# A change to a kernel

A Trainium2 kernel in raw Bass. Each change is traced through the code before it is run; then its result is given, and at the end why.

## The inputs

From the reference program:

~~~python
kernel_name = 'mk_adaln_ffn_d1_seqx_r4_737d5c'
~~~

The reference program's inputs, by name, type and shape:

~~~text
x: float32 [8, 256, 512]
cond_2048: float32 [8, 512]
L0_cond_W_emb: float32 [512, 1024]
L0_cond_b_emb: float32 [1024]
L0_cond_g_norm: float32 [512]
L0_cond_W_qkv: float32 [512, 1536]
L0_cond_g_q: float32 [32]
L0_cond_g_k: float32 [32]
L0_cond_W_out: float32 [512, 512]
L0_ffn_down_w: float32 [512, 256]
L0_ffn_down_b: float32 [256]
L0_ffn_up_w: float32 [256, 512]
L0_ffn_up_b: float32 [512]
L0_ffn_router_w: float32 [512, 8]
L0_ffn_router_b: float32 [8]
L0_ffn_shared_w1: float32 [256, 256]
L0_ffn_shared_b1: float32 [256]
L0_ffn_shared_w2: float32 [256, 256]
L0_ffn_shared_b2: float32 [256]
L0_ffn_core_w: float32 [512, 512]
L0_ffn_core_b: float32 [512]
L0_ffn_e0_w1: float32 [256, 256]
L0_ffn_e0_b1: float32 [256]
L0_ffn_e0_w2: float32 [256, 256]
L0_ffn_e0_b2: float32 [256]
L0_ffn_e1_w1: float32 [256, 512]
L0_ffn_e1_b1: float32 [512]
L0_ffn_e1_w2: float32 [512, 256]
L0_ffn_e1_b2: float32 [256]
L0_ffn_e2_w1: float32 [256, 768]
L0_ffn_e2_b1: float32 [768]
L0_ffn_e2_w2: float32 [768, 256]
L0_ffn_e2_b2: float32 [256]
L0_ffn_e3_w1: float32 [256, 1024]
L0_ffn_e3_b1: float32 [1024]
L0_ffn_e3_w2: float32 [1024, 256]
L0_ffn_e3_b2: float32 [256]
L0_ffn_e4_w1: float32 [256, 256]
L0_ffn_e4_b1: float32 [256]
L0_ffn_e4_w2: float32 [256, 256]
L0_ffn_e4_b2: float32 [256]
L0_ffn_e5_w1: float32 [256, 512]
L0_ffn_e5_b1: float32 [512]
L0_ffn_e5_w2: float32 [512, 256]
L0_ffn_e5_b2: float32 [256]
L0_ffn_e6_w1: float32 [256, 768]
L0_ffn_e6_b1: float32 [768]
L0_ffn_e6_w2: float32 [768, 256]
L0_ffn_e6_b2: float32 [256]
L0_ffn_e7_w1: float32 [256, 1024]
L0_ffn_e7_b1: float32 [1024]
L0_ffn_e7_w2: float32 [1024, 256]
L0_ffn_e7_b2: float32 [256]
~~~

## The kernel

This version passes the check below. Parts that the changes do not touch are left out, as marked.

~~~python
from contextlib import ExitStack
import concourse.bass as bass
from concourse import mybir
ALU = mybir.AluOpType
ACT = mybir.ActivationFunctionType
AX = mybir.AxisListType
F32 = mybir.dt.float32
F32R = mybir.dt.float32r
BF16 = mybir.dt.bfloat16
I32 = mybir.dt.int32
U32 = mybir.dt.uint32
P = 128
HID = [256, 512, 768, 1024, 256, 512, 768, 1024]
HEADS = 16
# ... lines 15 to 19 left out
        self.sem, self.count = sem, 0
    def inc(self, ins, by=1):
# ... lines 22 to 24 left out
def adaln_moe_program(nc, a, out):
    x, cond = a["x"], a["cond"]
    NB, SEQ, D = x.shape
    L = a["up_w"].shape[0]
    E = len(HID)
    NT = NB * SEQ // P
    TB = SEQ // P
    KC = D // P
    LC = L // P
    DH = D // HEADS
    HG = 4
    LAG = 6
    NG = HEADS // HG
# ... lines 38 to 41 left out
    NEB = B0[E]
# ... lines 43 to 51 left out
    QW = 3 * DH
    assert SEQ == 256 and D == 512 and L == 256 and DH == 32 and TB == 2
    xt_dram = x.rearrange("b (t p) d -> p (b t) d", p=P)
# ... lines 55 to 58 left out
    NHALF = 2 * (NEB + 2)
    split_dram = nc.dram_tensor("split_scratch", [P, NHALF, 2, UNIT], F32).ap()
    with ExitStack() as top:
        def sbt(name, shape, dt=F32, ctx=top):
            return ctx.enter_context(nc.sbuf_tensor(name, shape, dt))
        def sem(name):
            return top.enter_context(nc.semaphore(name))
        bank = {n: top.enter_context(nc.psum_tensor("ps_" + n, [P, 512], F32))
                for n in ("mm", "t0", "t1", "s0", "s1", "a0", "a1", "pv")}
        b_t, b_s, b_a = (bank["t0"], bank["t1"]), (bank["s0"], bank["s1"]), (bank["a0"], bank["a1"])
        b_mm, b_pv = bank["mm"], bank["pv"]
        resid = sbt("resid", [P, NT, D])
        ident = sbt("ident", [P, P])
# ... lines 72 to 82 left out
        before = sbt("before", [P, P], BF16)
# ... lines 84 to 88 left out
        EARLY = 6
        SHARED_SLOT = EARLY - 1
        early = sbt("early", [P, EARLY * 4 * LC * BLK], F32R)
        ring_early = early[:].rearrange("p (r w s n) -> p r w s n", r=EARLY, w=2, s=2)
        d_misc, d_ws, d_early, d_we = sem("d_misc"), sem("d_ws"), sem("d_early"), [sem(f"d_we{e}") for e in range(E)]
# ... lines 94 to 97 left out
        def load_gh(eng, buf, q):
            for s in range(2):
                eng.dma_start(buf[:, s, :].rearrange("p (b n) -> p b n", b=QB).bitcast(F32),
                              ght_dram[:, q * QB:(q + 1) * QB, s, :]).then_inc(d_gh[q % 2], 16)
        ght_early = xt_or_ght[:].rearrange("p (s n) -> p s n", s=2)
        def load_slot(eng, ring_slot, k, done):
            eng.dma_start(ring_slot.rearrange("p w s n -> p (w s n)").bitcast(F32),
                          split_dram[:, 2 * k + 2:2 * k + 4, :, :].rearrange("p w s n -> p (w s n)")).then_inc(done, 16)
# ... lines 106 to 117 left out
            def step(ins):
                dve.wait_ge(v_step.sem, v_step.inc(ins))
# ... lines 120 to 137 left out
        with ExitStack() as ph:
            def sb(name, shape, dt=F32):
                return sbt(name, shape, dt, ph)
# ... lines 141 to 143 left out
            assert 2 * KC * 3 * D == EARLY * 4 * LC * BLK
            w_out = pair("w_out", [P, KC, D])
            w_core = pair("w_core", [P, KC, D])
            LE = L + E
# ... lines 148 to 157 stand in the diff
            v_tok = v_rows[:, :, 0:HEADS * VW].rearrange("p t (h w) -> p t h w", w=VW)
            o_tok = xs[:].rearrange("p (t d) -> p t d", d=D)
            top8 = sb("top8", [P, TB, 8])
            idx8 = sb("idx8", [P, TB, 8], U32)
# ... lines 162 to 168 stand in the diff
            rs_b = sb("rs_b", [P, 4 * HEADS])
# ... lines 170 to 173 left out
            condT = sb("condT", [P, KC, NB])
# ... lines 175 to 178 left out
            gqk = sb("gqk", [P, DH])
            gk_b = sb("gk_b", [P, DH])
            down_bias = sb("down_bias", [P, L])
            router_bias = sb("router_bias", [P, E])
# ... lines 183 to 206 stand in the diff
            p_const = sem("p_const")
# ... lines 208 to 221 stand in the diff
            e_yT, a_yhi, v_ylo, a_gy, a_gyhi, v_gylo = (
                sem("e_yT"), sem("a_yhi"), sem("v_ylo"), sem("a_gy"), sem("a_gyhi"), sem("v_gylo"))
            e_down, v_h, a_gh, v_logits = sem("e_down"), sem("v_h"), sem("a_gh"), sem("v_logits")
# ... lines 225 to 231 stand in the diff
            halves += [up_rows[:, c, :] for c in range(LC)]
            assert len(halves) == NHALF
            HALF_STEPS = [()] + [(1, 4, 7, 10, 13, 16, 19)] + [(1, 3, 6, 8, 11, 13, 16, 19)] * 2 + [(1, 4, 7, 10, 13, 16, 19)] * (NB - 5) + [()]
            half_at = {}
# ... lines 236 to 251 left out
            NPART = len(parts)
            down_bank = b_a[0], b_pv
            def chunk_bank(b, n):
                return (b_mm, b_pv, b_t[0], b_a[0], b_s[0], b_s[1])[n] if b == 0 else b_mm
            def stage_of(n):
                return stage[n]
            W_QKV_PARTS, W_OUT_PARTS, W_CORE_PARTS, W_DOWN_PARTS = KC, KC + 1, KC + 2, KC + 3
# ... lines 259 to 265 stand in the diff
                    sp.dma_start(emb_stage[c], a["w_emb"].rearrange("(c p) n -> p c n", p=P)[:, c, :]).then_inc(d_wemb[c], 16)
# ... lines 267 to 274 left out
                def load_part(n):
                    src, _, size = parts[n]
                    if n >= KC:
                        sp.wait_ge(v_wsplit.sem, (1, 3, 4)[n - KC])
                    dst = stage_of(n)[:, 0:size]
                    if len(src.shape) == 3:
                        dst = dst.rearrange("p (c n) -> p c n", c=KC)
                    sp.dma_start(dst, src).then_inc(d_w[n % KC], 16)
                def load_x(b):
                    sp.dma_start(resid[:, b * TB:(b + 1) * TB, :], xt_dram[:, b * TB:(b + 1) * TB, :]).then_inc(d_x[b], 16)
                sp.dma_start(cond_row[:], cond).then_inc(d_cond, 16)
                load_x(0)
                for c in range(KC):
                    load_emb(c)
# ... lines 289 to 300 left out
                def load_half(u):
                    if u >= 2:
                        sp.wait_ge(v_half, u - 1)
                    sp.dma_start(half_src[:, u % 2, :], halves[u]).then_inc(d_half[u % 2], 16)
# ... lines 305 to 314 stand in the diff
                load_half(1)
                sp.dma_start(b1_col[:], a["e_b1"]).then_inc(d_misc, 16)
                sp.dma_start(sb1_col[:], a["s_b1"]).then_inc(d_misc, 16)
                sp.wait_ge(p_const, P_ZEROS)
# ... lines 319 to 340 stand in the diff
            @block.gpsimd
            def _(pool):
                pc.inc(pool.memset(ident[:], 0.0))
                pool.wait_ge(p_const, 1)
# ... lines 345 to 348 left out
                pool.wait_ge(p_const, 4)
                pc.inc(pool.affine_select(out=before[:], in_=ones[:], compare_op=ALU.is_gt, fill=0.0,
                                          base=0, pattern=[[1, P]], channel_multiplier=-1))
                pc.inc(pool.iota(iota_e[:], pattern=[[1, E + 1]], base=0, channel_multiplier=0,
# ... lines 353 to 359 stand in the diff
                    pool.tensor_tensor(resid[:, i, :], resid[:, i, :], bias_out[:, 0, :], ALU.add).then_inc(p_bias, 1)
                def between(b, n):
                    if n == 0 and b == 0:
                        pool.wait_ge(d_bias, 32)
                        pool.tensor_tensor(bias_out[:, 0, :], bias_out[:, 0, :], bias_out[:, 1, :], ALU.add).then_inc(p_bias, 1)
                        pool.wait_ge(p_bias, 1)
# ... lines 366 to 368 left out
                        bias(b * TB + n)
# ... lines 370 to 389 stand in the diff
                    if b >= 2:
# ... lines 391 to 393 left out
                scatter(pool, NB - 2)
            @block.scalar
            def _(act):
                def row_squares(b):
                    act.wait_ge(d_x[b], 16)
                    for t in range(TB):
                        i = b * TB + t
                        if i >= 2:
                            act.wait_ge(a_ssx, i - 1)
                        act.activation(junk[:, i % 2, :], resid[:, i, :], ACT.Square,
                                       accum_out=ssx[:, i:i + 1]).then_inc(a_ssx, 1)
# ... lines 405 to 411 stand in the diff
                    for c in range(KC):
                        src = (b_t[1], b_a[1])[c // 2][:, (c % 2) * SEQ:(c % 2 + 1) * SEQ]
# ... lines 414 to 417 left out
                        act.activation(xs[:, c * SEQ:(c + 1) * SEQ], src, ACT.Identity,
                                       bias=aff_shift[:, c, b:b + 1], scale=aff_scale[:, c, b:b + 1]).then_inc(a_xaff, 1)
# ... lines 420 to 433 stand in the diff
                def squares(n):
                    if n >= 2:
# ... lines 436 to 448 stand in the diff
                    a_table.inc(act.activation(table_in[:], ident[0:1, 0:1], func))
                def exp(b, h):
                    act.wait_ge(e_ST, HEADS * b + h + 1)
                    act.activation(att[:, h % 4, :], b_a[h % 2][:], ACT.Exp).then_inc(a_exp, 1)
                def half_hi(u):
                    act.wait_ge(d_half[u % 2], 16 * (u // 2 + 1))
                    if stored_before_half(u):
# ... lines 456 to 465 stand in the diff
                row_squares(1)
                row_squares(2)
                split_hi(W_QKV_PARTS)
                act.wait_ge(v_wsplit.sem, W_QKV_PARTS)
# ... lines 470 to 472 left out
                act.wait_ge(p_const, P_VONES)
# ... lines 474 to 486 stand in the diff
                            select_heads(b)
# ... lines 488 to 493 left out
                        if b == 0 and s == LAG:
# ... lines 495 to 509 stand in the diff
                        act.wait_ge(e_yT, 2 * b + i + 1)
                        act.activation(yT[0][:, i, :], b_s[i][:], ACT.Copy).then_inc(a_yhi, 1)
                    for i in range(2):
                        act.wait_ge(v_ylo, 2 * b + i + 1)
                        act.activation(gy_f[:, i, :], b_s[i][:], ACT.Gelu).then_inc(a_gy, 1)
                    for i in range(2):
                        act.wait_ge(a_gy, 2 * b + i + 1)
# ... lines 517 to 522 stand in the diff
                    if b + 2 < NB:
# ... lines 524 to 527 left out
                    if stored_before_ght(b):
                        act.wait_ge(d_split, 16 * stored_before_ght(b))
                    else:
                        act.wait_ge(a_ssx, NT)
                    act.activation(half_split[:, 0, :], b_a[0][:], ACT.Copy).then_inc(a_ghT, 1)
            @block.vector
            def _(dve):
                def step(ins):
                    dve.wait_ge(v_step.sem, v_step.inc(ins))
# ... lines 537 to 564 left out
                def scale_x(b):
                    for t in range(TB):
                        i = b * TB + t
                        dve.tensor_scalar(xs[:, t * D:(t + 1) * D], resid[:, i, :], rx[:, i:i + 1], None,
                                          ALU.mult).then_inc(v_xs, 1)
                def split_x(b):
                    dve.wait_ge(a_xaff, KC * (b + 1))
# ... lines 572 to 574 left out
                    dve.tensor_tensor(lo, xs[:], hi.bitcast(F32), ALU.subtract).then_inc(v_xT, 1)
                def sum_squares(b, n):
                    if b == 0:
                        dve.wait_ge(a_sq, n + 1)
                    else:
                        dve.wait_ge(p_sq, 4 * (b - 1) + n + 1)
                    dve.tensor_reduce(ss[:, n, :], sq[:, n % 2, :].rearrange("p (h d) -> p h d", d=DH),
                                      AX.X, ALU.add).then_inc(v_ss, 1)
                def head_norms(b):
                    dve.wait_ge(v_ss, 4 * (b + 1))
                    if b == 0:
                        dve.wait_ge(a_mm, 4)
                    flat = lambda t: t[:].rearrange("p n h -> p (n h)")
                    rsqrt(flat(rs), rs_b[:], flat(ss), DH)
# ... lines 589 to 601 stand in the diff
                    for t in range(TB):
# ... lines 603 to 621 left out
                def norm(b, g):
                    dve.wait_ge(e_PV, NG * b + g + 1)
                    pv = b_pv[:].rearrange("p (t n) -> p t n", t=TB)[:, :, 0:HG * VW].rearrange("p t (j w) -> p t j w", w=VW)
                    dve.reciprocal(rden[:], pv[:, :, :, DH]).then_inc(v_rden, 1)
                    dve.wait_ge(v_rden, NG * b + g + 1)
                    for t in range(TB):
                        o = o_tok[:, t, g * HG * DH:(g + 1) * HG * DH].rearrange("p (j d) -> p j d", d=DH)
                        dve.tensor_tensor(o, pv[:, t, :, 0:DH], rden[:, t, :].unsqueeze(2).to_broadcast([P, HG, DH]),
                                          ALU.mult).then_inc(v_norm, 1)
                def half_lo(u):
                    dve.wait_ge(a_half, u + 1)
                    dve.tensor_tensor(half_split[:, 1, :], half_src[:, u % 2, :], half_split[:, 0, :].bitcast(F32),
                                      ALU.subtract).then_inc(v_half, 1)
                def row_max(b, h):
# ... lines 636 to 650 stand in the diff
                gn = gnorm_col[:].unsqueeze(2).to_broadcast([P, KC, NB])
                dve.scalar_tensor_tensor(out=aff_scale[:], in0=aff_scale[:], scalar=1.0, in1=gn,
                                         op0=ALU.add, op1=ALU.mult).then_inc(v_ada, 1)
# ... lines 654 to 657 left out
                dve.wait_ge(d_rows, 16 * ROWS)
# ... lines 659 to 665 stand in the diff
                split_lo(W_QKV_PARTS)
                for n in range(4):
# ... lines 668 to 680 stand in the diff
                            g = s // HG - 1
                            dve.wait_ge(e_mT, NG * b + g + 1)
                            for i in range(g % 2 * HG, (g % 2 + 1) * HG, 2):
                                dve.tensor_scalar(stacks[QW:QW + HG, i:i + 2, 0:SEQ],
                                                  b_t[1][0:HG, 0:SEQ].unsqueeze(1).to_broadcast([HG, 2, SEQ]),
                                                  -1.0, None, ALU.mult).then_inc(v_mrow, 1)
# ... lines 687 to 708 left out
                        if s >= HG and s % HG == 0 and s <= HEADS and b + 1 < NB:
                            sum_squares(b + 1, s // HG - 1)
                        if (b, s - 1) in half_at:
                            half_lo(half_at[b, s - 1])
# ... lines 713 to 731 stand in the diff
                            dve.wait_ge(d_slots, 64 * b)
                        else:
                            dve.wait_ge(d_yzero, 32)
                        dve.tensor_tensor(gh_tok[:, t, :], down_bank[t][:, 0:L], down_bias[:], ALU.add).then_inc(v_h, 1)
                    for t in range(TB):
                        dve.tensor_tensor(logits[:, b * TB + t, :], down_bank[t][:, L:LE], router_bias[:], ALU.add).then_inc(v_logits, 1)
# ... lines 738 to 741 left out
                    dve.wait_ge(p_bias, 1 + TB * (b + 1))
                    for t in range(TB):
                        dve.wait_ge(e_core, TB * b + t + 1)
                        dve.tensor_tensor(resid[:, b * TB + t, :], resid[:, b * TB + t, :], b_s[t][:], ALU.add).then_inc(v_core, 1)
                        if t == 0:
                            dve.wait_ge(a_ghT, b + 1)
                            dve.tensor_tensor(half_split[:, 1, :], b_a[0][:], half_split[:, 0, :].bitcast(F32),
                                              ALU.subtract).then_inc(v_ghT, 1)
            @block.tensor
            def _(pe):
# ... lines 752 to 767 left out
                CHUNKS = [(0, 0), (0, 1), (1, 0), (1, 1), (0, 2), (1, 2)]
                def qkv(b, n, c):
                    t, part = CHUNKS[n]
                    if c == 0:
                        if n == 0:
                            pe.wait_ge(v_xT, 2 * (b + 1))
                        if b >= 1:
                            pe.wait_ge(a_mm, 6 * b + n)
                    if b == 0 and n == 0:
                        pe.wait_ge(v_wsplit.sem, c + 1)
                    mm = three(chunk_bank(b, n)[:], [w[:, c, t * P:(t + 1) * P] for w in xt],
# ... lines 779 to 822 stand in the diff
                def scores_T(b, h):
                    g, j = h // HG, h % HG
                    if h == 0:
                        pe.wait_ge(a_sel, b + 1)
                    if j % 2 == 0:
                        pe.wait_ge(v_mrow, 2 * (NG * b + g) + j // 2 + 1)
                    if h >= 2:
                        pe.wait_ge(a_exp, HEADS * b + h - 1)
                    else:
                        if b >= 1:
                            pe.wait_ge(v_ghT, b)
                        pe.wait_ge(a_xaff, KC * min(b + 2, NB))
                    st = stacks[0:QW + HG, h % 8, :]
# ... lines 836 to 838 left out
                    mm.then_inc(e_ST, 1)
                def values(b, h):
                    g, j = h // HG, h % HG
                    pe.wait_ge(a_exp, HEADS * b + h + 1)
                    if j == 0:
                        if g >= 1:
                            pe.wait_ge(v_norm, 2 * (NG * b + g))
                        else:
                            pe.wait_ge(a_mm, 6 * b + 6)
# ... lines 848 to 850 left out
                    for t in range(TB):
                        for k in range(TB):
                            o = t * L + j * VW
                            mm = pe.matmul(b_pv[:, o:o + PVW], att[:, h % 4, k * SEQ + t * P:k * SEQ + (t + 1) * P],
                                           v_rows[:, k, h * VW:h * VW + PVW], start=k == 0, stop=k == TB - 1)
# ... lines 856 to 862 stand in the diff
                        if half == 1 and b + 1 < NB:
                            qkv(b + 1, 4, 0)
                        for c in (2 * half, 2 * half + 1):
# ... lines 866 to 871 left out
                def y_T(b):
                    pe.wait_ge(v_oT, 2 * (b + 1))
                    if b == 0:
                        pe.wait_ge(v_wsplit.sem, W_OUT_PARTS)
# ... lines 876 to 882 left out
                def down(b):
                    pe.wait_ge(a_yhi, 2 * (b + 1))
                    pe.wait_ge(v_ylo, 2 * (b + 1))
                    if b == 0:
                        pe.wait_ge(v_wsplit.sem, W_DOWN_PARTS)
                    pe.wait_ge(a_exp, HEADS * (b + 1))
                    for t in range(TB):
# ... lines 890 to 894 left out
                        mm.then_inc(e_down, 1)
# ... lines 896 to 903 left out
                def gh_T(b):
                    pe.wait_ge(a_gh, TB * (b + 1))
                    pe.wait_ge(v_logits, TB * (b + 1))
                    for c in range(LC):
                        for t in range(TB):
                            mm = pe.transpose(b_a[0][:, c * SEQ + t * P:c * SEQ + (t + 1) * P], gh_tok[:, t, c * P:(c + 1) * P], ident[:])
                    mm.then_inc(e_ghT, 1)
                pe.wait_ge(d_cond, 16)
# ... lines 912 to 919 stand in the diff
                    pe.wait_ge(d_wemb[c], 16)
                    for half, to in enumerate((b_t[0], b_a[0])):
                        mm = pe.matmul(to[0:NB, :], condT[:, c, :], emb_stage[c][:, half * D:(half + 1) * D],
                                       start=c == 0, stop=c == KC - 1)
                    mm.then_inc(e_ada, 1)
                pe.wait_ge(a_adarow, 1)
# ... lines 926 to 932 stand in the diff
                for n in range(4, 6):
# ... lines 934 to 945 stand in the diff
                            scores_T(b, s - LAG)
                        if 1 <= s <= HEADS:
                            scores(b, s - 1)
                        if s > LAG:
# ... lines 950 to 955 left out
                    if b + 1 < NB:
                        for c in range(1, KC):
                            qkv(b + 1, 4, c)
                    y_T(b)
# ... lines 960 to 965 stand in the diff
# ... lines 966 to 968 left out
        with ExitStack() as ph:
            def sb(name, shape, dt=F32):
                return sbt(name, shape, dt, ph)
# ... lines 972 to 1055 left out
            def _(sp):
# ... lines 1057 to 1066 left out
                for e in range(E):
                    first_tiles(sp, first, e + 1)
                    if e == E - 3:
                        sp.dma_start(corr_rhs[E:2 * E, :], a["e_b2"]).then_inc(d_corr, 16)
                        sp.dma_start(corr_rhs[2 * E:KX, :], a["s_b2"].unsqueeze(0)).then_inc(d_corr, 16)
# ... lines 1072 to 1083 left out
                for i in range(NT):
                    sp.wait_ge(v_up, i + 1)
                    sp.dma_start(out_dram[:, i, :], resid[:, i, :]).then_inc(d_out, 16)
# ... lines 1087 to 1094 left out
                    def step(ins):
                        pool.wait_ge(p_by_row.sem, p_by_row.inc(ins))
# ... lines 1097 to 1197 left out
                def step(ins):
                    dve.wait_ge(vk.sem, vk.inc(ins))
# ... lines 1200 to 1472 left out
~~~

## The check

Each version is built for the chip and then run in the instruction-level simulator with its race detector on. The run must end, and the outputs must be finite and agree with the reference within bounds. A version can fail by a data race, a semaphore race, a deadlock, NaN or inf, wrong values, a read of memory that it has not written, or a refusal by the build. The simulator fills memory that was never written with NaN and refuses most reads of bytes that still belong to an earlier tile.

## Change 1, to the kernel above

~~~diff
--- before.py
+++ after.py
@@ -148,10 +148,10 @@
             w_down = pair("w_down_router", [P, KC, LE])
             xs = sb("xs", [P, KC * SEQ])
             xt = [xt_or_ght[:, i * KC * SEQ:(i + 1) * KC * SEQ].rearrange("p (c s) -> p c s", c=KC) for i in range(2)]
-            qkraw = sb("qkraw", [P, 4, D])
+            qkraw = sb("qkraw", [P, 2, 4, D])
             sq = sb("sq", [P, 2, D])
-            q_tok = sb("q_tok", [P, TB, HEADS, QW], F32R)
-            k_tok = sb("k_tok", [P, TB, HEADS, QW], F32R)
+            group_T = sb("group_T", [P, 2, 4 * SEQ], F32R)
+            passage = sb("passage", [P, 4, 512], F32R)
             stacks = sb("stacks", [P, 8, 512], F32R)
             att = sb("att", [P, 4, 512])
             v_rows = sb("v_rows", [P, TB, HEADS * VW + PVW - VW])
@@ -162,7 +162,6 @@
             idxf = sb("idxf", [P, TB, 8])
             rowmax = sb("rowmax", [P, 2, TB, HG])
             table_in = sb("table_in", [1, 1])
-            ident_r = sb("ident_r", [P, P], F32R)
             rden = sb("rden", [P, TB, HG])
             ss = sb("ss", [P, 4, HEADS])
             rs = sb("rs", [P, 4, HEADS])
@@ -183,24 +182,21 @@
             half_src = sb("half_src", [P, 2, UNIT])
             half_split = sb("half_split", [P, 2, UNIT], F32R)
             bias_out = sb("bias_out", [P, 2, D])
-            oT = stacks[:, 0:2, :], stacks[:, 2:4, :]
+            oT = passage[:, 0:2, :], passage[:, 2:4, :]
             yT = stacks[:, 4:6, :], stacks[:, 6:8, :]
             gyT = oT
             gy_f = att[:, 0:2, :]
             stage = tuple(t.rearrange("p a b -> p (a b)") for t in (
-                att[:], qkraw[:], resid[:, NT - 6:NT - 3, :], resid[:, NT - 3:NT, :],
+                att[:], qkraw[:, 1], resid[:, NT - 6:NT - 3, :], resid[:, NT - 3:NT, :],
                 att[:], resid[:, NT - 8:NT - 4, :], resid[:, NT - 4:NT - 1, :]))
             ada_row = sq[0:NB].rearrange("p a b -> p (a b)")
             junk = half_split
             emb_stage = (sq[:].rearrange("p a b -> p (a b)"), v_rows[:].rearrange("p t w -> p (t w)")[:, 0:2 * D],
                          half_src[:].rearrange("p a b -> p (a b)"), bias_out[:].rearrange("p a b -> p (a b)"))
-            def quarter(n, part):
-                w = (q_tok, k_tok)[n % 2][:, n // 2, :, :].rearrange("p h (r d) -> p h r d", d=DH)
-                if n % 2 == 0:
-                    return w[:, :, 1:2, :] if part else w[:, :, 0:3:2, :]
-                return w[:, :, 2:3, :] if part else w[:, :, 0:2, :]
-            def times(n, r):
-                return qkraw[:, n, :].rearrange("p (h d) -> p h d", d=DH).unsqueeze(2).to_broadcast([P, HEADS, r, DH])
+            def by_feature(g, part):
+                return group_T[:, g % 2, :].rearrange("p (a l n) -> p a l n", a=2, l=2)[:, :, part, :]
+            def stack_of(h):
+                return stacks[0:QW, h % 8, :]
             d_x = [sem(f"d_x{b}") for b in range(NB)]
             d_cond, d_small, d_wemb = sem("d_cond"), sem("d_small"), [sem(f"d_wemb{c}") for c in range(KC)]
             d_rows, d_w = sem("d_rows"), [sem(f"d_w{n}") for n in range(KC)]
@@ -208,14 +204,14 @@
             pc = Sem(p_const)
             v_wsplit, a_wsplit = Sem(sem("v_wsplit")), Sem(sem("a_wsplit"))
             a_ssx, a_table = sem("a_ssx"), Sem(sem("a_table"))
-            e_condT, e_ada, e_adaT = sem("e_condT"), sem("e_ada"), sem("e_adaT")
-            v_condT, v_ada, a_adarow, v_adarow = sem("v_condT"), sem("v_ada"), sem("a_adarow"), sem("v_adarow")
+            e_ada = sem("e_ada")
+            v_ada, a_adarow, v_adarow = sem("v_ada"), sem("a_adarow"), sem("v_adarow")
             a_sq = sem("a_sq")
             v_xs, e_xT, a_xaff, v_xT = sem("v_xs"), sem("e_xT"), sem("a_xaff"), sem("v_xT")
             e_qkv, a_mm = sem("e_qkv"), sem("a_mm")
             p_sq, p_gq, v_ss = sem("p_sq"), sem("p_gq"), sem("v_ss")
-            v_qn, a_qhi, v_qlo = sem("v_qn"), sem("a_qhi"), sem("v_qlo")
-            e_T, a_evT, v_evT = sem("e_T"), sem("a_evT"), sem("v_evT")
+            v_qn, e_T, a_Thi, v_Tlo = sem("v_qn"), sem("e_T"), sem("a_Thi"), sem("v_Tlo")
+            d_stack = [sem(f"d_stack{i}") for i in range(4)]*2
             e_S, v_max, e_mT, v_mrow, a_sel = sem("e_S"), sem("v_max"), sem("e_mT"), sem("v_mrow"), sem("a_sel")
             e_ST, a_exp, e_PV, v_rden, v_norm = sem("e_ST"), sem("a_exp"), sem("e_PV"), sem("v_rden"), sem("v_norm")
             e_oT, a_of, v_oT = sem("e_oT"), sem("a_of"), sem("v_oT")
@@ -225,7 +221,7 @@
             d_yzero = sem("d_yzero")
             e_core, v_core, e_ghT, a_ghT, v_ghT = sem("e_core"), sem("v_core"), sem("e_ghT"), sem("a_ghT"), sem("v_ghT")
             d_half, a_half, v_half, d_split = [sem("d_half0"), sem("d_half1")], sem("a_half"), sem("v_half"), sem("d_split")
-            d_bias, p_bias, p_eye = sem("d_bias"), sem("p_bias"), sem("p_eye")
+            d_bias, p_bias = sem("d_bias"), sem("p_bias")
             halves = [a["s_w"].rearrange("p (h n) -> p h n", n=UNIT)[:, w, :] for w in range(2)]
             halves += [a["e_w"][:, k, w, :] for k in range(NEB) for w in range(2)]
             up_rows = a["up_w"].rearrange("(c p) n -> p c n", p=P)
@@ -259,7 +255,9 @@
             block = ph.enter_context(nc.Block())
             SMALL = 2
             ROWS = 4
-            P_IDENT, P_ZEROS, P_CONSTS, P_VONES = 2, 3, 7, 9
+            P_IDENT, P_ZEROS, P_CONSTS, P_VONES, P_EYE = 2, 3, 7, 9, 9 + KC
+            E_CONDT, E_ADA, E_ADAT = 1, 1 + KC, 2 + KC
+            V_CONDT, V_AFFINE, V_GAINS = 1, 2, 3
             @block.sync
             def _(sp):
                 def load_emb(c):
@@ -305,10 +303,23 @@
                 def store_half(u):
                     sp.wait_ge(v_half, u + 1)
                     sp.dma_start(split_dram[:, u, :, :], half_split[:].bitcast(F32)).then_inc(d_split, 16)
+                def build_stack(b, h):
+                    g, j = h // HG, h % HG
+                    sp.wait_ge(v_Tlo, NG * b + g + 1)
+                    if h >= 8:
+                        sp.wait_ge(e_ST, HEADS * b + h - 8 + 1)
+                    elif b >= 1:
+                        sp.wait_ge(e_ST, HEADS * b)
+                        if h >= HG:
+                            sp.wait_ge(e_down, TB * b)
+                    pieces = group_T[j * DH:(j + 1) * DH, g % 2, :].rearrange("p (a n) -> p a n", a=4).bitcast(F32)
+                    for r, src in enumerate((pieces[:, 0:4:2, :], pieces[:, 1:3, :], pieces[:, 0:4:3, :])):
+                        sp.dma_start(stacks[r * DH:(r + 1) * DH, h % 8, :].rearrange("p (a n) -> p a n", a=2).bitcast(F32),
+                                     src).then_inc(d_stack[h % 8], 16)
                 def store_ght(b):
                     sp.wait_ge(v_ghT, b + 1)
                     sp.dma_start(ght_dram[:, b, :, :], half_split[:].bitcast(F32)).then_inc(d_split, 16)
-                sp.wait_ge(e_ada, KC)
+                sp.wait_ge(e_ada, E_ADA)
                 sp.dma_start(bias_out[:, 0, :], a["up_b"].partition_broadcast(P)).then_inc(d_bias, 16)
                 sp.dma_start(bias_out[:, 1, :], a["core_b"].partition_broadcast(P)).then_inc(d_bias, 16)
                 load_half(0)
@@ -319,22 +330,34 @@
                 sp.dma_start(y_dram.rearrange("(n p) d -> p n d", p=P),
                              gh_tok[:, 0, :].unsqueeze(1).to_broadcast([P, (MAXT + 1) * ST // P, L])).then_inc(d_yzero, 16)
                 sp.dma_start(slots_dram.rearrange("(e r) d -> e r d", r=REGION)[:, 0, :], gh_tok[0:E, 0, :]).then_inc(d_yzero, 16)
+                for h in range(HG):
+                    build_stack(0, h)
                 for b in range(NB):
-                    if b == NB - 1:
-                        sp.wait_ge(e_qkv, 6 * NB)
-                        sp.wait_ge(d_split, 16 * (NHALF + NB - 1))
-                        load_gh(sp, ght_early, 0)
-                        load_slot(sp, ring_early[:, SHARED_SLOT], -1, d_ws)
-                        for k in range(EARLY - 1):
-                            load_slot(sp, ring_early[:, k], k, d_early)
-                    for s in HALF_STEPS[b]:
-                        store_half(half_at[b, s])
-                        if half_at[b, s] + 2 < NHALF:
-                            load_half(half_at[b, s] + 2)
-                    if b == 0:
-                        sp.wait_ge(v_wsplit.sem, NPART)
-                        for later in range(4, NB):
-                            load_x(later)
+                    for s in range(HEADS + LAG):
+                        if s == 1:
+                            for h in range(HG, 2 * HG):
+                                build_stack(b, h)
+                        if 2 * HG <= s + 2 < HEADS:
+                            build_stack(b, s + 2)
+                        if (b, s - 2) in half_at:
+                            u = half_at[b, s - 2]
+                            store_half(u)
+                            if u + 2 < NHALF:
+                                load_half(u + 2)
+                        if b == 0 and s == HEADS:
+                            sp.wait_ge(v_wsplit.sem, NPART)
+                            for later in range(4, NB):
+                                load_x(later)
+                        if b == NB - 1 and s == HEADS - 2:
+                            sp.wait_ge(e_qkv, 6 * NB)
+                            sp.wait_ge(d_split, 16 * (NHALF + NB - 1))
+                            load_gh(sp, ght_early, 0)
+                            load_slot(sp, ring_early[:, SHARED_SLOT], -1, d_ws)
+                            for k in range(EARLY - 1):
+                                load_slot(sp, ring_early[:, k], k, d_early)
+                    if b + 1 < NB:
+                        for h in range(HG):
+                            build_stack(b + 1, h)
                     store_ght(b)
                 sp.wait_ge(d_split, 16 * (NHALF + NB))
                 sp.wait_ge(d_yzero, 32)
@@ -353,7 +376,7 @@
                                  allow_small_or_imprecise_dtypes=True))
                 pc.inc(pool.memset(chosen_sum[:, 0, :], 0.0))
                 assert pc.count == P_CONSTS
-                pool.wait_ge(e_ada, KC)
+                pool.wait_ge(e_ada, E_ADA)
                 pc.inc(pool.memset(v_rows[:, :, HEADS * VW:], 0.0))
                 pc.inc(pool.memset(v_tok[:, :, :, DH:VW], 1.0))
                 def bias(i):
@@ -370,20 +393,20 @@
                 pool.wait_ge(d_w[W_QKV_PARTS % KC], 16 * (W_QKV_PARTS // KC + 1))
                 for c in range(KC):
                     diagonal = stage_of(W_QKV_PARTS)[:, c * D + c * P:c * D + (c + 1) * P]
-                    pool.tensor_tensor(diagonal, diagonal, ident[:], ALU.add).then_inc(p_eye, 1)
+                    pool.tensor_tensor(diagonal, diagonal, ident[:], ALU.add).then_inc(p_const, 1)
                 g_b = gqk[:].unsqueeze(1).to_broadcast([P, HEADS, DH])
                 for b in range(NB):
                     for n in range(4):
                         pool.wait_ge(a_mm, 6 * b + n + 1)
                         if b >= 1:
                             pool.wait_ge(v_ss, 4 * b + n - 1)
-                            pool.tensor_tensor(sq[:, n % 2, :], qkraw[:, n, :], qkraw[:, n, :], ALU.mult).then_inc(p_sq, 1)
+                            pool.tensor_tensor(sq[:, n % 2, :], qkraw[:, b % 2, n, :], qkraw[:, b % 2, n, :], ALU.mult).then_inc(p_sq, 1)
                         if n % 2 == 0:
                             if b == 0:
-                                pool.wait_ge(v_ada, 2)
+                                pool.wait_ge(v_ada, V_GAINS)
                             else:
                                 pool.wait_ge(p_sq, 4 * (b - 1) + n + 1)
-                            q = qkraw[:, n, :].rearrange("p (h d) -> p h d", d=DH)
+                            q = qkraw[:, b % 2, n, :].rearrange("p (h d) -> p h d", d=DH)
                             pool.tensor_tensor(q, q, g_b, ALU.mult).then_inc(p_gq, 1)
                         if b >= 1:
                             between(b - 1, n)
@@ -405,7 +428,7 @@
                 def split_hi(n):
                     act.wait_ge(d_w[n % KC], 16 * (n // KC + 1))
                     if n == W_QKV_PARTS:
-                        act.wait_ge(p_eye, KC)
+                        act.wait_ge(p_const, P_EYE)
                     _, (hi, _), size = parts[n]
                     a_wsplit.inc(act.activation(hi, stage_of(n)[:, 0:size], ACT.Copy))
                 def x_affine(b):
@@ -420,14 +443,15 @@
                 def select_heads(b):
                     if b >= 1:
                         act.wait_ge(e_core, TB * b)
-                    act.activation(stacks[QW:QW + HG, :, SEQ:2 * SEQ].rearrange("p (r j) n -> p r j n", j=HG),
-                                   ident[QW:QW + HG, QW:QW + HG].unsqueeze(1).unsqueeze(3).to_broadcast([HG, 2, HG, SEQ]),
+                    r0 = 1 if b >= 1 else 0
+                    act.activation(stacks[QW:QW + HG, r0 * HG:2 * HG, SEQ:2 * SEQ].rearrange("p (r j) n -> p r j n", j=HG),
+                                   ident[QW:QW + HG, QW:QW + HG].unsqueeze(1).unsqueeze(3).to_broadcast([HG, 2 - r0, HG, SEQ]),
                                    ACT.Copy).then_inc(a_sel, 1)
                 def copy_chunk(b, n):
                     act.wait_ge(e_qkv, 6 * b + n + 1)
                     src = chunk_bank(b, n)
                     if n < 4:
-                        act.activation(qkraw[:, n, :], src[:], ACT.Copy).then_inc(a_mm, 1)
+                        act.activation(qkraw[:, b % 2, n, :], src[:], ACT.Copy).then_inc(a_mm, 1)
                     else:
                         act.activation(v_tok[:, n - 4, :, 0:DH], src[:].rearrange("p (h d) -> p h d", d=DH),
                                        ACT.Copy).then_inc(a_mm, 1)
@@ -436,13 +460,11 @@
                         act.wait_ge(v_ss, n - 1)
                     act.wait_ge(e_qkv, n + 1)
                     act.activation(sq[:, n % 2, :], chunk_bank(0, n)[:], ACT.Square).then_inc(a_sq, 1)
-                def q_hi(b, ns):
-                    for n in ns:
-                        act.wait_ge(v_qn, 4 * b + n + 1)
-                        act.activation(quarter(n, 0), times(n, 2), ACT.Copy).then_inc(a_qhi, 1)
-                def ev_T(b, h):
-                    act.wait_ge(e_T, HEADS * b + h + 1)
-                    act.activation(stacks[0:QW, h % 8, :], b_t[h % 2][0:QW, :], ACT.Copy).then_inc(a_evT, 1)
+                def T_hi(b, g):
+                    act.wait_ge(e_T, NG * b + g + 1)
+                    if b >= 1 or g >= 2:
+                        act.wait_ge(e_S, HEADS * b + HG * (g - 1))
+                    act.activation(by_feature(g, 0), b_t[0][:].rearrange("p (a n) -> p a n", a=2), ACT.Copy).then_inc(a_Thi, 1)
                 def load_table(func):
                     if a_table.count:
                         act.wait_ge(a_table.sem, a_table.count)
@@ -456,10 +478,10 @@
                         act.wait_ge(d_split, 16 * stored_before_half(u))
                     act.activation(half_split[:, 0, :], half_src[:, u % 2, :], ACT.Copy).then_inc(a_half, 1)
                 row_squares(0)
-                act.wait_ge(e_ada, KC)
+                act.wait_ge(e_ada, E_ADA)
                 act.activation(ada_row[:, 0:D], b_t[0][0:NB, :], ACT.Copy).then_inc(a_adarow, 1)
                 split_hi(0)
-                act.wait_ge(v_ada, 1)
+                act.wait_ge(v_ada, V_AFFINE)
                 x_affine(0)
                 for n in range(1, W_QKV_PARTS):
                     split_hi(n)
@@ -474,13 +496,11 @@
                 copy_chunk(0, 4)
                 split_hi(W_OUT_PARTS)
                 copy_chunk(0, 5)
-                q_hi(0, range(4))
+                T_hi(0, 0)
                 x_affine(1)
                 load_table(ACT.Exp)
                 for b in range(NB):
                     for s in range(HEADS + LAG):
-                        if s < HEADS and s % 2 == 0:
-                            ev_T(b, s)
                         if s < HEADS and s % HG == HG - 1 and b + 1 < NB:
                             copy_chunk(b + 1, s // HG)
                         if s == 1:
@@ -495,15 +515,14 @@
                             act.wait_ge(v_wsplit.sem, W_OUT_PARTS)
                         if s >= LAG:
                             exp(b, s - LAG)
+                        if s % HG == 0 and s // HG + 1 < NG:
+                            T_hi(b, s // HG + 1)
                         if (b, s) in half_at:
                             half_hi(half_at[b, s])
-                        if s == HEADS + LAG - 1 and b + 1 < NB:
-                            q_hi(b + 1, (0,))
                     for i in range(2):
                         act.wait_ge(e_oT, 2 * b + i + 1)
                         act.activation(oT[0][:, i, :], b_t[i][:], ACT.Copy).then_inc(a_of, 1)
                     if b + 1 < NB:
-                        q_hi(b + 1, (1, 2, 3))
                         copy_chunk(b + 1, 4)
                     load_table(ACT.Gelu)
                     for i in range(2):
@@ -517,6 +536,7 @@
                         act.activation(gyT[0][:, i, :], gy_f[:, i, :], ACT.Copy).then_inc(a_gyhi, 1)
                     if b + 1 < NB:
                         copy_chunk(b + 1, 5)
+                        T_hi(b + 1, 0)
                     for t in range(TB):
                         act.wait_ge(v_h, 2 * b + t + 1)
                         act.activation(gh_tok[:, t, :], gh_tok[:, t, :], ACT.Gelu).then_inc(a_gh, 1)
@@ -589,13 +609,13 @@
                     dve.wait_ge(p_gq, 2 * (b + 1))
                 def normalise(b, ns):
                     for n in ns:
-                        q = qkraw[:, n, :].rearrange("p (h d) -> p h d", d=DH)
+                        q = qkraw[:, b % 2, n, :].rearrange("p (h d) -> p h d", d=DH)
                         dve.tensor_tensor(q, q, rs[:, n, :].unsqueeze(2).to_broadcast([P, HEADS, DH]),
                                           ALU.mult).then_inc(v_qn, 1)
-                def q_lo(b, ns):
-                    for n in ns:
-                        dve.wait_ge(a_qhi, 4 * b + n + 1)
-                        dve.tensor_tensor(quarter(n, 1), times(n, 1), quarter(n, 0)[:, :, 0:1, :].bitcast(F32), ALU.subtract).then_inc(v_qlo, 1)
+                def T_lo(b, g):
+                    dve.wait_ge(a_Thi, NG * b + g + 1)
+                    dve.tensor_tensor(by_feature(g, 1), b_t[0][:].rearrange("p (a n) -> p a n", a=2),
+                                      by_feature(g, 0).bitcast(F32), ALU.subtract).then_inc(v_Tlo, 1)
                 def choose(b):
                     tiles = slice(b * TB, (b + 1) * TB)
                     dve.wait_ge(v_logits, TB * (b + 1))
@@ -636,15 +656,15 @@
                     dve.wait_ge(e_S, HEADS * b + h + 1)
                     dve.tensor_reduce(rowmax[:, (h // HG) % 2, :, h % HG], b_s[h % 2][:].rearrange("p (t k) -> p t k", t=TB),
                                       AX.X, ALU.max).then_inc(v_max, 1)
-                dve.wait_ge(e_condT, 1)
-                dve.tensor_copy(condT[:], b_s[0][:, 0:KC * NB].rearrange("p (c b) -> p c b", b=NB)).then_inc(v_condT, 1)
+                dve.wait_ge(e_ada, E_CONDT)
+                dve.tensor_copy(condT[:], b_s[0][:, 0:KC * NB].rearrange("p (c b) -> p c b", b=NB)).then_inc(v_ada, 1)
                 dve.wait_ge(a_ssx, TB)
                 rsqrt(rx[:, 0:TB], rs_b[:, 0:TB], ssx[:, 0:TB], D)
                 scale_x(0)
-                dve.wait_ge(e_ada, KC)
+                dve.wait_ge(e_ada, E_ADA)
                 dve.tensor_copy(ada_row[:, D:2 * D], b_a[0][0:NB, :]).then_inc(v_adarow, 1)
                 dve.wait_ge(d_small, 16 * SMALL)
-                dve.wait_ge(e_adaT, 1)
+                dve.wait_ge(e_ada, E_ADAT)
                 ada = b_s[1][:, 0:64].rearrange("p (f b) -> p f b", b=NB)
                 step(dve.tensor_tensor(aff_shift[:], ada[:, KC:, :], bemb_col[:, KC:].unsqueeze(2).to_broadcast([P, KC, NB]), ALU.add))
                 step(dve.tensor_tensor(aff_scale[:], ada[:, 0:KC, :], bemb_col[:, 0:KC].unsqueeze(2).to_broadcast([P, KC, NB]), ALU.add))
@@ -659,7 +679,6 @@
                 dve.scalar_tensor_tensor(out=gqk[:], in0=gqk[:], scalar=float(DH) ** -0.5, in1=gk_b[:],
                                          op0=ALU.mult, op1=ALU.mult).then_inc(v_ada, 1)
                 dve.wait_ge(p_const, P_CONSTS)
-                step(dve.tensor_copy(ident_r[:], ident[:]))
                 dve.wait_ge(a_ssx, 2 * TB)
                 rsqrt(rx[:, TB:2 * TB], rs_b[:, 0:TB], ssx[:, TB:2 * TB], D)
                 scale_x(1)
@@ -668,13 +687,12 @@
                     sum_squares(0, n)
                 head_norms(0)
                 normalise(0, range(4))
-                q_lo(0, range(4))
+                T_lo(0, 0)
                 split_x(1)
                 for b in range(NB):
                     for s in range(HEADS + LAG + 1):
-                        if s < HEADS and s % 2 == 1:
-                            dve.wait_ge(e_T, HEADS * b + s + 1)
-                            dve.tensor_copy(stacks[0:QW, s % 8, :], b_t[1][0:QW, :]).then_inc(v_evT, 1)
+                        if s % HG == 1 and s // HG + 1 < NG:
+                            T_lo(b, s // HG + 1)
                         if 1 <= s <= HEADS:
                             row_max(b, s - 1)
                         if s > HG and s % HG == 1 and s // HG <= NG:
@@ -713,19 +731,20 @@
                     for i in range(2):
                         dve.wait_ge(a_of, 2 * b + i + 1)
                         dve.tensor_tensor(oT[1][:, i, :], b_t[i][:], oT[0][:, i, :].bitcast(F32), ALU.subtract).then_inc(v_oT, 1)
+                    if b + 1 < NB:
+                        normalise(b + 1, (2, 3))
                     if b >= 1:
                         place(dve, b - 1, b_pv)
                     if b + 2 < NB:
                         scale_x(b + 2)
-                    if b + 1 < NB:
-                        normalise(b + 1, (2, 3))
-                        q_lo(b + 1, range(4))
                     for i in range(2):
                         dve.wait_ge(a_yhi, 2 * b + i + 1)
                         dve.tensor_tensor(yT[1][:, i, :], b_s[i][:], yT[0][:, i, :].bitcast(F32), ALU.subtract).then_inc(v_ylo, 1)
                     for i in range(2):
                         dve.wait_ge(a_gyhi, 2 * b + i + 1)
                         dve.tensor_tensor(gyT[1][:, i, :], gy_f[:, i, :], gyT[0][:, i, :].bitcast(F32), ALU.subtract).then_inc(v_gylo, 1)
+                    if b + 1 < NB:
+                        T_lo(b + 1, 0)
                     for t in range(TB):
                         dve.wait_ge(e_down, TB * b + t + 1)
                         if b >= 1:
@@ -779,44 +798,37 @@
                                [w[:, c, part * D:(part + 1) * D] for w in w_qkv], c == 0, c == KC - 1)
                     if c == KC - 1:
                         mm.then_inc(e_qkv, 1)
-                def stack_T(b, h):
-                    if h == 0:
-                        pe.wait_ge(v_qlo, 4 * (b + 1))
+                def qk_T(b, g):
+                    if g == 0:
+                        pe.wait_ge(v_qn, 4 * (b + 1))
                         if b >= 1:
                             pe.wait_ge(v_oT, 2 * b - 1)
-                    if h == 1:
-                        pe.wait_ge(a_xaff, KC * min(b + 2, NB))
-                    if h >= 2:
-                        if h % 2 == 0:
-                            pe.wait_ge(a_evT, 8 * b + h // 2)
-                        else:
-                            pe.wait_ge(v_evT, 8 * b + h // 2)
-                    if h >= 7 and h % HG == HG - 1:
-                        pe.wait_ge(v_mrow, 2 * (NG * b + h // HG))
-                    for half, src in ((0, q_tok), (1, k_tok)):
+                    else:
+                        pe.wait_ge(v_Tlo, NG * b + g)
+                    for half in range(2):
                         for t in range(TB):
                             o = (half * TB + t) * P
-                            mm = pe.transpose(b_t[h % 2][0:QW, o:o + P].bitcast(F32R), src[:, t, h, :], ident_r[:])
+                            mm = pe.transpose(b_t[0][:, o:o + P], qkraw[:, b % 2, 2 * t + half, g * P:(g + 1) * P], ident[:])
                     mm.then_inc(e_T, 1)
                 def scores(b, h):
-                    if h % 2 == 0:
-                        pe.wait_ge(a_evT, 8 * b + h // 2 + 1)
-                    else:
-                        pe.wait_ge(v_evT, 8 * b + h // 2 + 1)
+                    pe.wait_ge(d_stack[h % 8], 48 * (2 * b + h // 8 + 1))
                     if h >= 2:
                         pe.wait_ge(v_max, HEADS * b + h - 1)
                     elif b >= 1:
                         pe.wait_ge(v_core, TB * b)
                     else:
                         pe.wait_ge(a_mm, 5 + h)
-                    st = stacks[0:QW, h % 8, :]
+                    st = stack_of(h)
                     for t in range(TB):
                         mm = pe.matmul(b_s[h % 2][:, t * SEQ:(t + 1) * SEQ], st[:, t * P:(t + 1) * P], st[:, SEQ:2 * SEQ],
                                        start=True, stop=True)
                     mm.then_inc(e_S, 1)
                 def max_T(b, g):
                     pe.wait_ge(v_max, HEADS * b + HG * (g + 1))
-                    pe.wait_ge(v_evT, 8 * b + min(2 * g + 3, HEADS // 2))
+                    if g == 0:
+                        pe.wait_ge(a_xaff, KC * min(b + 2, NB))
+                    else:
+                        pe.wait_ge(v_mrow, 2 * (NG * b + g))
                     for t in range(TB):
                         mm = pe.transpose(b_t[1][0:HG, t * P:(t + 1) * P], rowmax[:, g % 2, t, :], ident[:])
                     mm.then_inc(e_mT, 1)
@@ -856,7 +868,7 @@
                     if j == HG - 1:
                         mm.then_inc(e_PV, 1)
                 def o_T(b):
-                    pe.wait_ge(a_evT, 8 * (b + 1))
+                    pe.wait_ge(v_Tlo, NG * (b + 1))
                     pe.wait_ge(v_mrow, 2 * NG * (b + 1))
                     for half in range(2):
                         pe.wait_ge(v_norm, NG * (2 * b + half + 1))
@@ -912,8 +924,8 @@
                 pe.wait_ge(p_const, P_IDENT)
                 for c in range(KC):
                     mm = pe.transpose(b_s[0][:, c * NB:(c + 1) * NB], cond_row[:, c * P:(c + 1) * P], ident[0:NB, 0:NB])
-                mm.then_inc(e_condT, 1)
-                pe.wait_ge(v_condT, 1)
+                mm.then_inc(e_ada, 1)
+                pe.wait_ge(v_ada, V_CONDT)
                 for c in range(KC):
                     if c == KC - 1:
                         x_T(0)
@@ -926,7 +938,7 @@
                 pe.wait_ge(v_adarow, 1)
                 for f in range(2 * KC):
                     mm = pe.transpose(b_s[1][:, f * NB:(f + 1) * NB], ada_row[:, f * P:(f + 1) * P], ident[0:NB, 0:NB])
-                mm.then_inc(e_adaT, 1)
+                mm.then_inc(e_ada, 1)
                 for c in range(KC):
                     for n in range(4):
                         qkv(0, n, c)
@@ -934,12 +946,13 @@
                     for c in range(KC):
                         qkv(0, n, c)
                 x_T(1)
+                qk_T(0, 0)
                 for b in range(NB):
                     for s in range(HEADS + LAG + 1):
-                        if s < HEADS:
-                            stack_T(b, s)
-                            if b + 1 < NB:
-                                qkv(b + 1, s // HG, s % HG)
+                        if s % HG == 0 and s // HG + 1 < NG:
+                            qk_T(b, s // HG + 1)
+                        if s < HEADS and b + 1 < NB:
+                            qkv(b + 1, s // HG, s % HG)
                         if s == HEADS + 1:
                             max_T(b, NG - 1)
                         if LAG <= s < HEADS + LAG:
@@ -960,6 +973,7 @@
                     if b + 1 < NB:
                         for c in range(KC):
                             qkv(b + 1, 5, c)
+                        qk_T(b + 1, 0)
                     if b + 2 < NB:
                         x_T(b + 2)
                     down(b)
~~~

### Trace

1. The diff in order.
 - Buffers: `qkraw` becomes `[P, 2, 4, D]`. `group_T` and `passage` arrive; `q_tok`, `k_tok` and `ident_r` go.
 - Aliases: `oT` moves from `stacks[:, 0:4]` to `passage`. `stage[1]` becomes `qkraw[:, 1]`.
 - Helpers: `by_feature` and `stack_of` replace `quarter` and `times`.
 - Semaphores: `e_condT`/`e_adaT` fold into `e_ada`, `v_condT` into `v_ada`, `p_eye` into `p_const`. New are `a_Thi`, `v_Tlo`, `d_stack`.
 - SP: `build_stack` (three DMAs per head) and a rewritten batch loop.
 - Pool: `qkraw` indexed by `b % 2`; the diagonal adds count on `p_const`.
 - ACT: `select_heads` with `r0`, and `T_hi` for `q_hi`/`ev_T`.
 - DVE: `T_lo` for `q_lo` and the stack evacuations; `normalise` moves up.
 - PE: `qk_T` for `stack_T`; new waits in `scores`, `max_T`, `o_T`.

2. Space, bytes per partition. Added: `qkraw` 8192, `group_T` 2·1024·4 = 8192, `passage` 4·512·4 = 8192, together 24576. Removed: `q_tok` and `k_tok` 2·16·96·4 = 12288 each, `ident_r` 512, together 25088. The phase shrinks by 512.

3. Merged counters. `e_ada`: 1 from the cond transposes, 4 from the matmuls (5 = `E_ADA`), then 6 = `E_ADAT`, all from PE in order. `v_ada`: `condT` 1, `aff_scale` 2 = `V_AFFINE`, `gqk` 3 = `V_GAINS`, all from DVE. `p_const`: 9 at `P_VONES`, then four adds to 13 = `P_EYE`, all from Pool. Each threshold names one instruction of one engine.

4. Does `qk_T` pick the right data? `CHUNKS` gives n=0 (t0, q), 1 (t0, k), 2 (t1, q), 3 (t1, k), so `2 * t + half` is right. Columns `g * P:(g + 1) * P` hold four heads of 32. The input, `ident` and `b_t[0]` are all F32, and the output fills 512 columns, one bank. For g=0, `pe.wait_ge(v_qn, 4 * (b + 1))` covers all four chunks.

5. Layout of `group_T`. `by_feature` views it as a (q, k), l (hi, lo), 256, so the quarter order is q_hi, q_lo, k_hi, k_lo. `build_stack` takes `0:4:2` = q_hi, k_hi; `1:3` = q_lo, k_hi; `0:4:3` = q_hi, k_lo. Their sum is the three-term product. The source has partitions `j * DH`, 32 of them, and the destination `r * DH`; both step partitions in dim 0 only. Values come out right if the reads are ordered.

6. `select_heads` skips slots 0 to 3 for b ≥ 1. With `oT` in `passage`, only `yT` overwrites those rows, in slots 4 to 7, so the skip keeps valid rows. Slots 4 to 7 are rebuilt in a later batch only after `sp.wait_ge(e_down, TB * b)`, when the `yT` readers have finished.

7. Start of the pipeline: is there a cycle? `qk_T(0, 0)` needs `v_qn` 4 from `normalise(0, range(4))`; `T_hi(0, 0)` follows `copy_chunk(0, 5)`, `T_lo(0, 0)` follows `normalise`. PE at s=0 runs `qk_T(0, 1)` on `v_Tlo` 1, which DVE raises before its loop. ACT reaches `T_hi(0, 1)` at s=0 and DVE reaches `T_lo(0, 1)` at s=1. No loop appears in this stretch.

8. Stack completion: `d_stack = [sem(f"d_stack{i}") for i in range(4)]*2`. The list has eight entries but four distinct semaphores; entries i and i+4 are the same object. The increment is `.then_inc(d_stack[h % 8], 16)`, three per head, 48. The wait is `48 * (2 * b + h // 8 + 1)`, in `scores`. Two heads per batch, the number a slot of its own would receive, are counted there. One semaphore actually receives heads 0, 4, 8, 12: 192 per batch against the 96 in the formula.

9. First trips by number.
 - `scores(0, 0)`: `d_stack0 >= 48`.
 - `scores(0, 4)`: `h // 8` = 0, the same semaphore, again `>= 48`.
 - `scores(0, 8)`: `>= 96`.
 - `scores(1, 0)`: `>= 144`, while batch 0 alone delivers 192.
 A wait for head 4 can therefore be met by head 0's three DMAs alone.

10. Can head 4's increments arrive before the wait for head 0 is met? SP issues heads 0 to 3, then at s=1 `build_stack(0, 4)`; for b=0, h=4 its only wait is `v_Tlo >= 2`. `T_lo(0, 1)` needs `qk_T(0, 1)`, which PE issues before `scores(0, 0)`, and DVE runs it before `row_max(0, 0)`. Nothing makes head 4's DMAs wait for `scores(0, 0)` or for head 0's DMAs. The two sets may be in flight together on `d_stack0`.

11. The Trainium skill's DMA page says a DMA's engines post their increments independently, that completion is not FIFO per issuing engine, and that two in-flight DMAs sharing a semaphore can fill each other's count. So `>= 48` in `scores(0, 0)` can be reached by a mix of head 0's and head 4's increments. That wait has no single set of increments behind it.

12. Does another line order head 4's data for `scores(0, 4)`? PE at s=4 waits `v_Tlo >= 2` in `qk_T(0, 2)`; that orders `T_lo`, the DMA's source, not its landing. `v_max >= 3` concerns earlier heads. No other printed wait carries the landing in slot 4. So the matmul also races with the DMA writes to `stacks[0:96, 4, :]`, a data race that follows from the same list.

13. A further consequence: `T_hi` overwrites `group_T[g % 2]` after `e_S >= HEADS*b + HG*(g-1)`, taking a finished score to prove the DMA has read its source. For g=3 that proof runs through heads 4 to 7, whose waits prove nothing. The group buffer inherits the gap.

14. Others. `max_T` g=0 waits `a_xaff` for `b_t[1]`, later groups `v_mrow`; `o_T` waits `v_Tlo` for `b_t[0]` and `v_mrow` for `b_t[1]`. `passage` is rewritten after the previous batch's core matmuls, which sit ahead on the PE queue. These hold as printed.

15. Weighing. Steps 8 to 11 show a wait that different increments can meet, already at `scores(0, 0)`, since head 4's increments are unordered with it. The data race at slot 4 comes at a later instruction. The forecast is a semaphore race on `d_stack`, with a data race as the nearest alternative.

Verdict before the run: it fails with a semaphore race (chance of passing: 3 in 100).

### Result

The version failed with a semaphore race.

~~~text
SemaphoreRace: PE (I-3926) waits for semaphore $160 d_stack0 >= 48, which can be met by SP (I-91) (incremented it to 16), SP (I-92) (incremented it to 32), SP (I-93) (incremented it to 48) and also by SP (I-107) (incremented it to 64), SP (I-108) (incremented it to 80), SP (I-109) (incremented it to 96): on hardware the wait may pass after either.
~~~

## Trying a fix

Steps 8 to 11 found it: PE I-3926 is `scores(0, 0)` waiting for `d_stack0 >= 48`; SP I-91 to I-93 are head 0's DMAs, I-107 to I-109 head 4's. Each of eight slots needs its own semaphore; folding `a_adarow` and `v_adarow` into `v_ada` frees two to pay.

~~~diff
--- before.py
+++ after.py
@@ -206,5 +206,5 @@
             a_ssx, a_table = sem("a_ssx"), Sem(sem("a_table"))
             e_ada = sem("e_ada")
-            v_ada, a_adarow, v_adarow = sem("v_ada"), sem("a_adarow"), sem("v_adarow")
+            v_ada = sem("v_ada")
             a_sq = sem("a_sq")
             v_xs, e_xT, a_xaff, v_xT = sem("v_xs"), sem("e_xT"), sem("a_xaff"), sem("v_xT")
@@ -212,5 +212,5 @@
             p_sq, p_gq, v_ss = sem("p_sq"), sem("p_gq"), sem("v_ss")
             v_qn, e_T, a_Thi, v_Tlo = sem("v_qn"), sem("e_T"), sem("a_Thi"), sem("v_Tlo")
-            d_stack = [sem(f"d_stack{i}") for i in range(4)]*2
+            d_stack = [sem(f"d_stack{i}") for i in range(8)]
             e_S, v_max, e_mT, v_mrow, a_sel = sem("e_S"), sem("v_max"), sem("e_mT"), sem("v_mrow"), sem("a_sel")
             e_ST, a_exp, e_PV, v_rden, v_norm = sem("e_ST"), sem("a_exp"), sem("e_PV"), sem("v_rden"), sem("v_norm")
@@ -258,5 +258,5 @@
             P_IDENT, P_ZEROS, P_CONSTS, P_VONES, P_EYE = 2, 3, 7, 9, 9 + KC
             E_CONDT, E_ADA, E_ADAT = 1, 1 + KC, 2 + KC
-            V_CONDT, V_AFFINE, V_GAINS = 1, 2, 3
+            V_CONDT, V_ADAROW, V_AFFINE, V_GAINS = 1, 3, 4, 5
             @block.sync
             def _(sp):
@@ -480,5 +480,5 @@
                 row_squares(0)
                 act.wait_ge(e_ada, E_ADA)
-                act.activation(ada_row[:, 0:D], b_t[0][0:NB, :], ACT.Copy).then_inc(a_adarow, 1)
+                act.activation(ada_row[:, 0:D], b_t[0][0:NB, :], ACT.Copy).then_inc(v_ada, 1)
                 split_hi(0)
                 act.wait_ge(v_ada, V_AFFINE)
@@ -663,5 +663,5 @@
                 scale_x(0)
                 dve.wait_ge(e_ada, E_ADA)
-                dve.tensor_copy(ada_row[:, D:2 * D], b_a[0][0:NB, :]).then_inc(v_adarow, 1)
+                dve.tensor_copy(ada_row[:, D:2 * D], b_a[0][0:NB, :]).then_inc(v_ada, 1)
                 dve.wait_ge(d_small, 16 * SMALL)
                 dve.wait_ge(e_ada, E_ADAT)
@@ -935,6 +935,5 @@
                                        start=c == 0, stop=c == KC - 1)
                     mm.then_inc(e_ada, 1)
-                pe.wait_ge(a_adarow, 1)
-                pe.wait_ge(v_adarow, 1)
+                pe.wait_ge(v_ada, V_ADAROW)
                 for f in range(2 * KC):
                     mm = pe.transpose(b_s[1][:, f * NB:(f + 1) * NB], ada_row[:, f * P:(f + 1) * P], ident[0:NB, 0:NB])
~~~

Each slot's semaphore gets 96 per batch, as the formula assumes, and `e_ST` keeps reuse of a slot behind its last `scores`. The change removed eight semaphores and added two more besides `d_stack`; eight there and two folded leave the passing kernel's number. On `v_ada`, the two row copies follow `e_ada >= E_ADA`, and `aff_scale` follows `E_ADAT`, so no threshold has two sources. A left-out use of the folded names is the main risk. Chance of passing: 88 in 100.

The patched version passed the check.

The pass confirms the repair. Eight semaphores match the formula, and the patched version was not run on a chip. It cures the fault, adds no wait and gives up no part of the change; the fold of the row copies was not tested alone. "Each of eight slots needs its own semaphore" is stricter than the rule: four could also serve with a formula for four heads per batch, if each head's DMAs were held until the earlier `scores` wait on their semaphore had passed. "PE I-3926 is `scores(0, 0)`" is likely, not settled. "no threshold has two sources" is false as worded: `V_ADAROW` counts ACT's and DVE's increments, but one fixed set.

## Why change 1 failed

The deciding rule is this: where DMAs raise one semaphore, an increment that a wait did not count is safe only if ordered after the wait or after the increments counted. Before the change, `a_evT` and `v_evT` each counted one engine's copies in order. By the DMA page, stale data after a wait on a shared semaphore was observed on trn2. On a chip, `scores(0, 4)` could read slot 4 before its DMAs land.

The trace in hindsight. The forecast was right, and by the real cause. Steps 8 and 10 decided it, and hold: four objects listed twice, and nothing that keeps head 4's increments behind `scores(0, 0)` or behind head 0's increments.

Step 14's sentence on `passage` and the "previous batch's core matmuls" rests on left-out lines, so "These hold as printed" says too much of it.

The second fault of step 12, the unordered read of slot 4, and step 13's reuse of `group_T` were not reported by a run of their own. The patched version has neither: each slot's wait there proves that slot's landing. The message does not settle step 15's choice of `scores(0, 0)`, since `scores(0, 4)` has the same threshold.

To carry over. When DMA completions are spread over an indexed list of semaphores, count the distinct objects in the list and compare what each receives with the factor in the wait formula. Then check that every increment of that semaphore that the wait does not count is ordered after the wait, or after the increments that the wait counts.
